# A change to a kernel

A Trainium2 kernel in raw Bass. Each change is traced through the code before it is run; then its result is given, and at the end why.

## The inputs

From the reference program:

~~~python
kernel_name = 'mk_gnn_resnorm_d4_gnn_r8_2cb5a8'
~~~

The reference program's inputs, by name, type and shape:

~~~text
x: float32 [6250, 128]
src: int32 [206250]
dst: int32 [206250]
edge_attr_64: float32 [206250, 64]
edge_type_3: int32 [206250]
edge_weight: float32 [206250]
node_type_3: int32 [6250]
L0_gnn_W_e: float32 [3, 128, 128]
L0_gnn_b_e: float32 [3, 128]
L0_gnn_W_n: float32 [3, 128, 512]
L0_gnn_b_n: float32 [3, 128]
L1_gnn_weight: float32 [128, 128]
L1_gnn_bias: float32 [128]
L3_gnn_weight: float32 [128, 128]
L3_gnn_weight_edge: float32 [64, 128]
L3_gnn_bias: float32 [128]
~~~

## The kernel

This version passes the check below. Parts that the changes do not touch are left out, as marked.

~~~python
from contextlib import ExitStack
import concourse.bass as bass
from concourse import mybir
F32 = mybir.dt.float32
I32 = mybir.dt.int32
I16 = mybir.dt.int16
BF16 = mybir.dt.bfloat16
ALU = mybir.AluOpType
ACT = mybir.ActivationFunctionType
AX = mybir.AxisListType
P = 128
N, E, D, T, FE = 6250, 206250, 128, 3, 64
NB = -(-N // P)
# ... lines 14 to 20 left out
C = EC + 1
# ... lines 22 to 42 left out
TT = 16
TU = 4
TG = TT // TU
HB = -(-C // TT)
CW = HB * TT
SLOTS = P
CHUNKS = -(-E // SLOTS)
JB = 13
CP = -(-CHUNKS // JB)
CL = JB * SLOTS
OVR = P * JB
assert CP * JB == CHUNKS and FRONT + CP * CL <= EROWS and CP * CL - E <= FILL
NO_ROW = OVR - 1
GB = JB + NB
BATCHES = P // TT
S2 = 2
# ... lines 59 to 64 stand in the diff
def in_steps(eng, n, body):
    body(0)
    with eng.Fori(1, n, 1) as i:
        body(i)
BB = 4
# ... lines 70 to 82 left out
def build(nc, x, src, dst, attr, etype, weight, ntype, w_e, b_e, w_n, b_n, w1, b1, w3, w3e, b3, out):
    ctx = ExitStack()
    with ctx:
        ctx.enter_context(nc.allow_non_contiguous_dma(reason="node types, leftover edges"))
        def sb(name, cols, dt=F32, rows=P):
            return ctx.enter_context(nc.sbuf_tensor(name, [rows, cols], dt))
        def sem(name):
            return ctx.enter_context(nc.semaphore(name))
        def sems(name, n):
            return [sem(f"{name}{i}") for i in range(n)]
        edge_fields = nc.dram_tensor("edge_fields", (EROWS, NF), F32, kind="Internal").ap()
# ... lines 94 to 100 stand in the diff
        support = nc.dram_tensor("support", (NP, D), F32, kind="Internal").ap()
        spill2 = nc.dram_tensor("spill2", (OVR, D), F32, kind="Internal").ap()
        spill3 = nc.dram_tensor("spill3", (OVR, D), F32, kind="Internal").ap()
        X = sb("X", NB * D)
        X3 = X[:, :].rearrange("p (b f) -> p b f", b=NB)
        wide_ident = sb("wide_ident", 3 * P)
        ident = wide_ident[:, P:2 * P]
        before = sb("before", P)
        ones = sb("ones", P)
        iota = sb("iota", T * P)
        weT = sb("weT", T * D)
        wnT = sb("wnT", (T + 1) * T * D)
        w1s = sb("w1s", D)
        w3s = sb("w3s", D)
        w3es = sb("w3es", D, rows=FE)
        w3ew = sb("w3ew", D, rows=FE)
        bnb = sb("bnb", T * D)
        b1b = sb("b1b", D)
        b3b = sb("b3b", D)
        ntype_i = sb("ntype_i", NB, I32)
        ntype_f = sb("ntype_f", NB)
        nmask = sb("nmask", T * NB)
        bucket_of = sb("bucket_of", NG, I32, rows=1)
        start_of = sb("start_of", NG, I32, rows=1)
        node0 = sb("node0", NG)
        is_sorted = sb("is_sorted", 2, I32, rows=1)
        small = sb("small", 20 * NB)
        degs = sb("degs", 6 * NB)
        indeg, outdeg, first_edge, next_edge, row_f, node_id = (degs[:, i * NB:(i + 1) * NB] for i in range(6))
# ... lines 130 to 135 stand in the diff
            assert at + n <= big_words, (at, n, big_words)
            return big[:, at:at + n], at + n
        def cut4(at, width):
            c, at = cut(at, Q * U * width)
            return c.rearrange("p (q u r) -> p q u r", q=Q, u=U), at
        psum = ctx.enter_context(nc.psum_tensor("psum", [P, 8 * 512], F32))
        ps = [psum[:, i * 512:(i + 1) * 512] for i in range(8)]
        Fc, at = cut(0, C * NF)
# ... lines 144 to 151 left out
        next_c, at = cut(at, C)
# ... lines 153 to 157 left out
        dbkt, sbkt, dloc, sloc = keys
# ... lines 159 to 170 left out
        lo_hot, hots_at = cut(hots_at + C, 2 * P * TT // 2)
        hi_hot, hots_at = cut(hots_at, 2 * NB * TT // 2)
        lo_hot = lo_hot.bitcast(BF16).rearrange("p (k g c t) -> p k g c t", k=2, g=TG, t=TU)
        hi_hot = hi_hot.bitcast(BF16).rearrange("p (k g c t) -> p k g c t", k=2, g=TG, t=TU)
        at = max(at, hots_at)
# ... lines 176 to 242 left out
        s_hist_mm = sem("s_hist_mm")
        TB = 4
        PAIRS = NB // 2
        DST_REST = HB - PAIRS * TB
        def hist_hot(dve, lo, hi, n, c0, sl):
            at_least(dve, s_hist_mm, n - 1)
            cols_ = bass.ds(c0, TT)
            dve.tensor_tensor(lo_hot[:, sl, :, :, :], ramps(0, P), along_t(lo[:, cols_], P), ALU.is_equal)
            dve.tensor_tensor(hi_hot[:, sl, :, :, :], ramps(0, NB), along_t(hi[:, cols_], NB),
                              ALU.is_equal).then_inc(s_hist_hot, 1)
        def hist_sum(pe, to, n, sl, opens=False, closes=False):
            pe.wait_ge(s_hist_hot, n + 1)
            for t in range(TT):
                last = pe.matmul(to, lo_hot[:, sl, t // TU, :, t % TU], hi_hot[:, sl, t // TU, :, t % TU], start=opens and t == 0,
                                 stop=closes and t == TT - 1)
            last.then_inc(s_hist_mm, 1)
        ramp3 = ramp[:, :].rearrange("p (c t) -> p c t", t=TU)
        def ramps(c0, c1):
            return ramp3[:, c0:c1, :].unsqueeze(1).to_broadcast([P, TG, c1 - c0, TU])
# ... lines 262 to 268 stand in the diff
                for col, a in ((src_i, src), (dst_i, dst), (typ_i, etype), (w_c, weight)):
                    sp.dma_start(col[:, 0:EC], a[0:MAIN].rearrange("(p c) -> p c", p=P)).then_inc(s_edges, 16)
                sp.dma_start(next_i[:, 0:EC], dst[1:MAIN + 1].rearrange("(p c) -> p c", p=P)).then_inc(s_edges, 16)
# ... lines 272 to 287 left out
            def _(pool):
# ... lines 289 to 291 left out
                pool.iota(iota[:, :], pattern=[[KT, T], [1, P]], base=0, channel_multiplier=0,
                          allow_small_or_imprecise_dtypes=True).then_inc(s_cst, 1)
                pool.iota(iota_g, pattern=[[1, NG]], base=0, channel_multiplier=0,
                          allow_small_or_imprecise_dtypes=True).then_inc(s_cst, 1)
                pool.iota(ramp3, pattern=[[1, P], [0, TU]], base=0, channel_multiplier=0,
# ... lines 297 to 302 stand in the diff
                pool.affine_select(out=before[:, :], in_=before[:, :], compare_op=ALU.is_gt, fill=0.0,
                                   base=0, pattern=[[1, P]], channel_multiplier=-1).then_inc(s_cst, 1)
                pool.iota(F3[:, 0:EC, ORIG], pattern=[[1, EC]], base=0, channel_multiplier=EC,
                          allow_small_or_imprecise_dtypes=True).then_inc(s_orig, 1)
                pool.iota(F3[:, EC:C, ORIG], pattern=[[1, 1]], base=MAIN, channel_multiplier=1,
                          allow_small_or_imprecise_dtypes=True).then_inc(s_orig, 1)
            @block.scalar
            def _(act):
# ... lines 311 to 315 left out
                act.dma_start(bnb[:, :], b_n.rearrange("t (o f) -> o (t f)", o=1).to_broadcast([P, T * D])).then_inc(s_w, 16)
                act.dma_start(b1b[:, :], b1.rearrange("(o f) -> o f", o=1).to_broadcast([P, D])).then_inc(s_w, 16)
                act.dma_start(b3b[:, :], b3.rearrange("(o f) -> o f", o=1).to_broadcast([P, D])).then_inc(s_w, 16)
# ... lines 319 to 322 left out
                act.copy(weT[:, :], ps[0][:, 0:T * D]).then_inc(s_wTe, 1)
                for c in range(T + 1):
                    act.wait_ge(s_wT, T + T * (c + 1))
                    act.copy(wnT[:, c * T * D:(c + 1) * T * D], ps[1 + c][:, 0:T * D]).then_inc(s_wTe, 1)
                act.wait_ge(s_wT, T + T * (T + 1) + 1)
                act.copy(w3eT[:, :], ps[5][:, 0:FE]).then_inc(s_wTe, 1)
                act.wait_ge(s_wT, T + T * (T + 1) + 2)
                act.copy(w3ew[:, :], ps[6][0:FE, 0:D]).then_inc(s_wTe, 1)
                act.wait_ge(s_x, 32)
            @block.tensor
            def _(pe):
# ... lines 334 to 345 left out
                def ins(i, more=TB):
                    for j in range(more):
                        hist_sum(pe, in_count, i * TB + j, j % 2, opens=isinstance(i, int) and i + j == 0,
                                 closes=isinstance(i, int) and i * TB + j == HB - 1)
# ... lines 350 to 370 left out
                def link(ins):
                    dve.wait_ge(made, do(ins))
                return n, do, link
            def place(dve, do, link, bkt, base, kinds):
                link(dve.memset(pos, float(OUTSIDE)))
                masked, scanned, picked = {}, {}, {}
                for b in range(kinds + 2):
                    if b < kinds:
                        if b >= 2:
                            dve.wait_ge(s_v1, picked[b - 2])
                        masked[b] = do(dve.tensor_scalar(masks[b % 2], bkt, float(b), None, ALU.is_equal))
                    if 1 <= b <= kinds:
                        dve.wait_ge(s_v1, masked[b - 1])
                        scanned[b - 1] = do(dve.tensor_tensor_scan(scans[(b - 1) % 2], masks[(b - 1) % 2], masks[(b - 1) % 2],
                                                                   base[:, b - 1:b], ALU.add, ALU.bypass))
# ... lines 386 to 388 left out
            def count(dve, do, link, bkt, kinds):
                last = [0, 0]
                for b in range(kinds):
                    at_least(dve, s_v1, last[b % 2])
                    last[b % 2] = do(dve.tensor_scalar(masks[b % 2], bkt, float(b), 0.0, ALU.is_equal, ALU.add,
                                                       accum_out=tots[:, b:b + 1]))
                dve.wait_ge(s_v1, max(last))
            steps_done = [0]
            @block.vector
            def _(dve):
# ... lines 399 to 444 left out
                dve.wait_ge(s_hist_mm, HB)
# ... lines 446 to 469 left out
                for j, (g0, g1) in enumerate(halves):
                    part, w = slice(g0, g1), g1 - g0
# ... lines 472 to 493 left out
        def layer_norm(dve, link, h3, sq3, ask_sqrt, before_x=lambda: None, summed=False):
# ... lines 495 to 513 left out
            def link(self, ins):
                self.n += 1
                ins.then_inc(self.v, 1)
                self.dve.wait_ge(self.v, self.n)
# ... lines 518 to 553 left out
        with nc.Block() as block:
# ... lines 555 to 573 left out
            def _(dve):
# ... lines 575 to 595 left out
                def places(k, kinds, bkt, base, shift):
                    dve.wait_ge(s_counted, 2 * k + 2)
                    link(dve.tensor_copy(tots[:, 0:kinds], ps[2 * k + 1][:, 0:kinds]))
                    link(dve.tensor_tensor_scan(base, tots[:, 0:kinds], tots[:, 0:kinds], 0.0, ALU.add, ALU.bypass))
                    link(dve.tensor_tensor(base, base, tots[:, 0:kinds], ALU.subtract))
                    link(dve.tensor_tensor(base, base, ps[2 * k][:, 0:kinds], ALU.add))
                    place(dve, do, link, bkt, base, kinds)
# ... lines 603 to 608 left out
                with dve.If(given == 0):
                    places(0, P, dloc[:, 0:C], bases1, -1)
                    def step(i):
                        for h in range(SQ):
                            at_least(dve, s_row[h], i * (16 * SU))
# ... lines 614 to 677 left out
        CF = (SLOTS + CL) * NF
        chunk_f, at = cut(0, CF)
        chunk3 = chunk_f.rearrange("p (e r) -> p e r", r=NF)
        GR = 4
        took, at = cut(at, GR * SLOTS * NF)
        took4 = took.rearrange("p (k e r) -> p k e r", k=GR, r=NF)
        valid, at = cut(at, 2 * SLOTS)
        sb_st, at = cut(at, 2 * SLOTS)
# ... lines 686 to 693 stand in the diff
        first_i = first_i.bitcast(I32)
        spill_f, at = cut(at, 4 * NB)
        s_blank = sem("s_blank")
        s_chunk = sem("s_chunk")
# ... lines 698 to 703 left out
        s_slot_e = sem("s_slot_e")
        s_slot_w = sem("s_slot_w")
# ... lines 706 to 708 left out
        def slots_of(n):
            if n < JB:
                return chunk3[:, SLOTS * (n + 1):SLOTS * (n + 2), :]
            return took4[:, (n - JB) % GR, :, :]
        def slots_here(eng, n):
            if n < JB:
# ... lines 715 to 722 stand in the diff
                sp.wait_ge(s_blank, 3)
                rows = edge_fields[FRONT:FRONT + CP * CL, :].rearrange("(p c) r -> p (c r)", p=CP)
                halo = edge_fields[0:CP * CL, :].rearrange("(p c) r -> p (c r)", p=CP)[:, 0:SLOTS * NF]
                for p0, p1 in ((0, CP // 16 * 16), (CP // 16 * 16, CP)):
                    sp.dma_start(chunk_f[p0:p1, SLOTS * NF:CF], rows[p0:p1, :]).then_inc(s_chunk, 16)
                    sp.dma_start(chunk_f[p0:p1, 0:SLOTS * NF], halo[p0:p1, :]).then_inc(s_chunk, 16)
                sp.wait_ge(s_same, 1)
                sp.dma_start(same_row[:, 0:CHUNKS].rearrange("o (p j) -> (o p) j", j=JB), same[0:CP, :]).then_inc(s_same_st, 16)
# ... lines 731 to 737 stand in the diff
                        sp.dma_start(typed_msgs[n * P:(n + 1) * P, :], mrows[n % 2]).then_inc(s_mst[n % 2], 16)
                sp.wait_ge(s_mst[0], 16 * (NB // 2 + 1))
                sp.wait_ge(s_mst[1], 16 * (NB // 2))
                sp.wait_ge(s_same_st, 32)
                for k in range(2):
                    sp.wait_ge(s_slot_st[k], 16 * (GB // 2))
            @block.gpsimd
            def _(pool):
                pool.wait_ge(s_first, 1)
                for b in range(NB):
# ... lines 748 to 752 left out
                    pool.indirect_dma_start(
                        out=took[:, (b % GR) * SLOTS * NF:(b % GR + 1) * SLOTS * NF], out_offset=None, in_=edge_fields,
# ... lines 755 to 758 left out
            def _(dve):
# ... lines 760 to 771 left out
                link(dve.tensor_scalar(last_i.bitcast(I32), last_i.bitcast(I32), SLOTS.bit_length() - 1, None, ALU.logical_shift_right))
                link(dve.tensor_copy(row_f, last_i.bitcast(I32)))
                link(dve.tensor_scalar(back, row_f, float(SLOTS), None, ALU.mult))
                link(dve.tensor_tensor(ok, back, first_edge, ALU.is_ge))
# ... lines 776 to 785 stand in the diff
                do(dve.tensor_tensor(same, heads[:, 1:JB + 1], heads[:, 0:JB], ALU.is_equal))
                dve.wait_ge(s_pick, n[0])
                dve.sem_inc(s_same, 1)
                def pick(n):
# ... lines 790 to 792 left out
                    at_least(dve, s_slot_T, n - 1)
                    ok = valid[:, k * SLOTS:(k + 1) * SLOTS]
                    if n < JB:
                        link(dve.tensor_tensor(ok, here[:, :, DST], chunk3[:, SLOTS * n:SLOTS * (n + 1), DST], ALU.is_equal))
                    else:
                        link(dve.tensor_scalar(ok, here[:, :, DST], node_id[:, n - JB:n - JB + 1], None, ALU.is_equal))
                    dve.scalar_tensor_tensor(sb_st[:, k * SLOTS:(k + 1) * SLOTS], here[:, :, SB], 1.0, ok,
                                             ALU.add, ALU.mult).then_inc(s_sb_st, 1)
                def split(n):
# ... lines 802 to 820 stand in the diff
                    k = n % 2
                    here = slots_of(n)
                    slots_here(act, n)
                    at_least(act, s_slot_T, n - 1)
                    act.copy(sl_st[:, k * SLOTS:(k + 1) * SLOTS], here[:, :, SLOC])
                    act.copy(w_st[:, k * SLOTS:(k + 1) * SLOTS], here[:, :, WGT]).then_inc(s_slw_st, 1)
                def store(n):
# ... lines 828 to 834 stand in the diff
                    act.copy(xTs[b % 2], ps[2 + b % 2][:, 0:P]).then_inc(s_xTe, 1)
                def message(b):
                    act.wait_ge(s_m, b + 1)
                    at_least(act, s_mst[b % 2], 16 * (b // 2))
                    act.activation(mrows[b % 2], ps[6 + b % 2][:, 0:T * D], ACT.Relu).then_inc(s_me, 1)
                for n in range(GB + 1):
                    if n < GB:
# ... lines 842 to 844 left out
                        if n - 1 < NB:
                            turned(n - 1)
                    if 2 <= n < NB + 2:
# ... lines 848 to 856 stand in the diff
                def message(b):
                    pe.wait_ge(s_xTe, b + 1)
# ... lines 859 to 865 stand in the diff
                        turn(n)
                    pe.wait_ge(s_sb_st, n + 1)
                    pe.wait_ge(s_slw_st, n + 1)
                    at_least(pe, s_slot_w, n - 1)
                    for r, st in enumerate((sl_st, sb_st, w_st)):
                        last = pe.transpose(ps[k][:, r * SLOTS:(r + 1) * SLOTS], st[:, k * SLOTS:(k + 1) * SLOTS], ident)
# ... lines 872 to 887 stand in the diff
        wadj_st = wadj_st.rearrange("p (k q s g) -> p k q s g", k=2, q=4, g=32)
        s_tab = sems("s_tab", 2)
        s_clear = sem("s_clear")
        s_hi_b = sem("s_hi_b")
        s_hot_b = sem("s_hot_b")
        s_mm_b = sem("s_mm_b")
        s_adj_e = sem("s_adj_e")
        s_wadj_st = sems("s_wadj_st", 2)
        s_adj_st = sems("s_adj_st", 2)
        NBATCH = GB * BATCHES
        def block_pairs(eng, body):
            body(0)
            with eng.Fori(1, GB // 2 - 1, 1) as i:
# ... lines 901 to 912 stand in the diff
                        sp.dma_start(adj[bass.ds(i * (2 * P) + k * P, P), :],
                                     adj_st[:, k, :, :].rearrange("p s g -> p (s g)")).then_inc(s_adj_st[k], 16)
                        for h in range(4):
                            sp.dma_start(wadj[bass.ds(i * (8 * P) + (k * 4 + h) * P, P), :].rearrange("(q p) x -> p q x", q=4),
                                         wadj_st[h * 32:(h + 1) * 32, k, :, :, :].rearrange("p q s g -> p q (s g)")
# ... lines 918 to 924 stand in the diff
                    sp.wait_ge(s_wadj_st[k], 64 * (GB // 2))
                    sp.wait_ge(s_adj_st[k], 16 * (GB // 2))
            @block.vector
            def _(dve):
                dve.memset(psum[:, :], 0.0).then_inc(s_clear, 1)
                def body(i):
                    for k in range(2):
# ... lines 932 to 948 stand in the diff
                def body(i):
                    for k in range(2):
                        for b in range(BATCHES):
                            n = i * (2 * BATCHES) + (k * BATCHES + b)
                            q = b % 2
# ... lines 954 to 965 stand in the diff
            def _(act):
                def body(i):
                    for k in range(2):
                        at_least(act, s_adj_st[k], i * 16)
# ... lines 970 to 979 stand in the diff
        sum_e, at = cut(at, NB * P)
        fld4, at = cut4(at, NF)
        fld4i = fld4.bitcast(I32)
        rel, at = cut(at, 2 * Q * U)
        rel3 = rel.rearrange("p (k q u) -> p k q u", k=2, q=Q)
        got4, at = cut4(at, D)
        hot4, at = cut4(at, T * P)
        hotd, at = cut(at, LAG * U * P)
        hotd4 = hotd.rearrange("p (q u r) -> p q u r", q=LAG, u=U)
        feat4, at = cut4(at, FE)
        e_sums = nc.dram_tensor("e_sums", (FE, NB * P), F32, kind="Internal").ap()
# ... lines 991 to 1002 left out
        def slot_free(eng, done, g):
            at_least(eng, done, g + (1 - Q))
# ... lines 1005 to 1011 left out
        def two_steps(eng, engine, table, first, second):
            def step(g0):
                peeled = isinstance(g0, int) and g0 == 0
# ... lines 1015 to 1027 left out
        def in_order(tiles):
            return iota[:, 0:P].unsqueeze(1).to_broadcast([P, tiles, P])
        def hot_of(col, tiles):
            return col.unsqueeze(2).to_broadcast([P, tiles, P])
        with nc.Block() as block:
# ... lines 1033 to 1060 left out
            def _(dve):
# ... lines 1062 to 1064 left out
                def one_hot(g, g0, h):
# ... lines 1066 to 1068 left out
                    dve.tensor_scalar(rel3[:, 0, h, :], fld4[:, h, :, KEY], first, None, ALU.subtract).then_inc(s_rel, 1)
                    dve.tensor_scalar(rel3[:, 1, h, :], fld4[:, h, :, DST], first, None, ALU.subtract).then_inc(s_rel, 1)
                    dve.wait_ge(s_rel, g * 2 + 1)
                    for u in range(U):
                        dve.tensor_scalar(hot4[:, h, u, :], iota[:, :], rel3[:, 0, h, u:u + 1], None, ALU.is_equal)
                    dve.wait_ge(s_rel, g * 2 + 2)
                    at_least(dve, s_mm, g + (1 - LAG))
                    dve.tensor_tensor(hotd4[:, h % LAG, :, :], in_order(U), hot_of(rel3[:, 1, h, :], U), ALU.is_equal).then_inc(s_hot, 1)
                def add(g, h, b):
                    dve.wait_ge(s_mm, g + 1)
                    at_least(dve, s_acc, g)
                    to = acc[:, bass.ds(b * (T * P), T * P)]
                    dve.tensor_tensor(to, ps[h][:, 0:T * P], to, ALU.add)
                    to = sum_e[0:FE, bass.ds(b * P, P)]
                    dve.tensor_tensor(to, ps[h][0:FE, T * P:(T + 1) * P], to, ALU.add).then_inc(s_acc, 1)
                two_steps(dve, mybir.EngineType.DVE, bucket_of, one_hot, add)
            @block.tensor
            def _(pe):
                def step(g0):
                    for h in range(Q):
# ... lines 1089 to 1095 left out
                        for u in range(U):
                            last = pe.matmul(ps[h][:, 0:T * P], got4[:, h, u, :], hot4[:, h, u, :],
                                             start=(u == 0), stop=(u == U - 1))
                        last.then_inc(s_mm, 1)
                in_groups(pe, step)
        sq4, S = (cut(i * NB * D, NB * D)[0] for i in range(2))
# ... lines 1102 to 1114 left out
        with nc.Block() as block:
# ... lines 1116 to 1132 left out
            def _(act):
                def batch(i, n):
# ... lines 1135 to 1137 left out
                    for k in range(n):
                        at_least(act, s_o4, i * BB + (k + 1 - BB))
                        act.copy(acc_st[k], acc[:, bass.ds(i * (BB * T * P) + k * (T * P), T * P)]).then_inc(s_as4, 1)
                    for k in range(n):
                        act.wait_ge(s_xT4, i * BB + (k + 1))
                        act.copy(xTs4[k], ps[k][:, 0:P]).then_inc(s_xTe4, 1)
                in_batches(act, batch)
            @block.vector
            def _(dve):
                chain.on(dve)
                chain.link(dve.tensor_scalar(h4, X[:, :], 2.0, None, ALU.mult))
                def batch(i, n):
                    for k in range(n):
                        h_b = h4[:, bass.ds(i * (BB * D) + k * D, D)]
                        for t in range(2 * T):
# ... lines 1153 to 1156 left out
                            to = {"accum_out": sm(0)[:, bass.ds(i * BB + k, 1)]} if t == 2 * T - 1 else {}
                            dve.scalar_tensor_tensor(h_b, row, nmask[:, bass.ds(i * BB + (k + (t % T) * NB), 1)], h_b,
                                                     ALU.mult, ALU.add, **to).then_inc(s_h4, 1)
# ... lines 1160 to 1168 left out
        with nc.Block() as block:
            @block.vector
            def _(dve):
# ... lines 1172 to 1174 left out
                n2, norm, z, lo, hi, ser, sel, t0 = (sm(i) for i in range(3, 11))
# ... lines 1176 to 1237 left out
            def _(act):
                chain.answer(act, 0, before_products[0])
                act.wait_ge(s_x1, 1)
                def batch(i, n):
                    for k in range(n):
                        at_least(act, s_xT5, i * BB + (k + 1 - BB))
                        act.copy(xst4[k], X[:, bass.ds(i * (BB * D) + k * D, D)]).then_inc(s_xs5, 1)
                    for k in range(n):
                        act.wait_ge(s_xT5, i * BB + (k + 1))
                        act.copy(xTs4[k], ps[k][:, 0:P]).then_inc(s_xTe5, 1)
                    for k in range(n):
                        act.wait_ge(s_o5, i * BB + (k + 1))
                        act.copy(S[:, bass.ds(i * (BB * D) + k * D, D)], ps[BB + k][:, 0:D]).then_inc(s_S5, 1)
# ... lines 1251 to 1266 left out
        S_over, at = cut(2 * NB * D, JB * D)
        RW, RT = 4, 2
        wring, at = cut(at, RW * HROW)
        wring = wring.rearrange("p (k x) -> p k x", k=RW)
        turned, at = cut(at, RT * HROW)
# ... lines 1272 to 1290 left out
        with nc.Block() as block:
# ... lines 1292 to 1312 left out
            def _(pe):
                for s in range(S2):
                    for m, j in enumerate(blocks7):
# ... lines 1316 to 1320 left out
                        for c, (q, b0, b1) in enumerate(parts7):
                            if s and m == 0:
                                evicted(pe, s - 1, c)
                            last = pe.matmul(ps[c][:, 0:(b1 - b0) * 32], rows, turned[:, n % RT, q * QROW + b0 * 32:q * QROW + b1 * 32],
                                             start=(m == 0), stop=(m == GB - 1))
                        last.then_inc(s_mm7, 1)
# ... lines 1327 to 1334 left out
            def _(act):
                for s in range(S2):
                    act.wait_ge(s_mm7, (s + 1) * GB)
                    for c in range(0, 8, 2):
                        spread_out(act.copy, s, c).then_inc(s_ev7_a, 1)
                for b in range(0, NB, QUAD):
                    n = min(QUAD, NB - b)
                    act.wait_ge(s_turn7, b + n)
                    act.copy(agg_st[:, b * D:(b + n) * D], ps[b // QUAD % 4][:, 0:n * P]).then_inc(s_agg7, 1)
            @block.vector
            def _(dve):
                def take(s):
                    dve.wait_ge(s_mm7, (s + 1) * GB)
# ... lines 1348 to 1394 left out
        CB = 4
# ... lines 1396 to 1401 left out
        terms_, at = cut(0, 3 * NB * D // 2)
        terms_ = terms_.bitcast(BF16).rearrange("p (k x) -> p k x", k=3)
        ring_a, at = cut(at, RA * CB * PW // 2)
        ring_a = ring_a.bitcast(BF16).rearrange("p (k j x) -> p k j x", k=RA, j=CB)
        over_T, at = cut(at, OVR)
        over_S, at = cut(at, OVR)
        same_b, at = cut(at, OVR)
        gained, at = cut(at, NB * D)
        flat, at = cut(at, NB * D)
        prim, at = cut(at, 2 * CB * P)
# ... lines 1412 to 1424 left out
        def load_adjacency(sp, v):
            sp.dma_start(same_b, same_row.to_broadcast([P, OVR])).then_inc(d_same, 16)
# ... lines 1427 to 1434 left out
        def split_first(act, v, rows):
            for r in range(PIECES):
# ... lines 1437 to 1439 left out
                act.copy(terms_[:, 0, here], rows[:, here]).then_inc(d_term_a, 1)
        def split_rest(dve, v, rows, scratch, scaled):
            for r in range(PIECES):
                here = slice(r * PB * D, (r + 1) * PB * D)
                step = 2 if scaled else 1
                if scaled:
                    dve.tensor_tensor(wide(rows)[:, r * PB:(r + 1) * PB, :], X3[:, r * PB:(r + 1) * PB, :],
                                      dinv[:, r * PB:(r + 1) * PB].unsqueeze(2).to_broadcast([P, PB, D]), ALU.mult).then_inc(d_term_v, 1)
                dve.wait_ge(d_term_a, v * PIECES + r + 1)
                dve.tensor_tensor(scratch[:, here], rows[:, here], terms_[:, 0, here], ALU.subtract).then_inc(d_term_v, 1)
# ... lines 1450 to 1452 left out
                dve.tensor_tensor(terms_[:, 2, here], scratch[:, here], terms_[:, 1, here], ALU.subtract).then_inc(d_terms, 1)
        def multiply(pe, v, c):
            blocks = chunk_blocks[c]
            for r in range(PIECES):
# ... lines 1457 to 1462 left out
                for s in range(PB):
                    b = r * PB + s
                    for k in range(3):
                        last = pe.matmul(ps[c % 2][:, 0:len(blocks) * P], terms_[:, k, b * D:(b + 1) * D],
                                         ring_a[:, m % RA, 0:len(blocks), s * P:(s + 1) * P],
                                         start=(b == 0 and k == 0), stop=(b == NB - 1 and k == 2))
                last.then_inc(d_piece, 1)
        def keep(act, v, c, to_prim):
# ... lines 1471 to 1474 left out
            last = None
            if over:
                last = act.copy(over_T.rearrange("p (k j) -> p j k", j=JB)[:, over[0]:over[-1] + 1, :],
                                ps[c % 2][:, 0:len(over) * P].rearrange("p (j k) -> p j k", k=P))
            if plain:
                last = act.copy(to_prim(c, plain), ps[c % 2][:, len(over) * P:len(blocks) * P])
            last.then_inc(d_kept, 1)
# ... lines 1482 to 1486 left out
        def turn_over(pe, v, by):
            pe.wait_ge(d_scan, v + 1)
            for j in range(JB):
                last = pe.matmul(ps[4 + j // CB][:, j % CB * P:(j % CB + 1) * P], over_S[:, j * P:(j + 1) * P], by, start=True, stop=True)
            last.then_inc(d_over, 1)
        def store_over(act, v, table):
            act.wait_ge(d_over, v + 1)
            for j in range(0, JB, CB):
                n = min(CB, JB - j)
                act.copy(over_R[:, j * D:(j + n) * D], ps[4 + j // CB][:, 0:n * D]).then_inc(d_over_e, 1)
# ... lines 1497 to 1507 left out
        with nc.Block() as block:
# ... lines 1509 to 1515 left out
            def _(pe):
                def turn(c):
                    plain = [j for j in chunk_blocks[c] if j >= JB]
                    if plain:
                        pe.wait_ge(d_kept, c + 1)
                        at_least(pe, d_back, c - SPILLED - 1)
                        for i, j in enumerate(plain):
                            last = pe.transpose(ps[2 + c % 2][:, i * P:(i + 1) * P],
                                                prim[:, (c % 2 * CB + i) * P:(c % 2 * CB + i + 1) * P], ident)
                        last.then_inc(d_turn, 1)
# ... lines 1526 to 1591 left out
        e_rows, at = cut(0, NB * P)
        h12, at = cut(at, NB * D)
# ... lines 1594 to 1603 left out
        with nc.Block() as block:
            @block.tensor
            def _(pe):
                pe.wait_ge(s_e_rows, 16)
                for b in range(NB):
                    to = ps[b % 8][:, 0:D]
                    at_least(pe, s_a12, b - 7)
                    pe.matmul(to, flat[:, b * P:(b + 1) * P], w3s[:, :], start=True, stop=False)
                    pe.matmul(to, e_rows[0:FE, b * P:(b + 1) * P], w3ew[:, :], start=False, stop=True).then_inc(s_o12, 1)
# ... lines 1613 to 1661 left out
~~~

## The check

Each version is built for the chip and then run in the instruction-level simulator with its race detector on. The run must end, and the outputs must be finite and agree with the reference within bounds. A version can fail by a data race, a semaphore race, a deadlock, NaN or inf, wrong values, a read of memory that it has not written, or a refusal by the build. The simulator fills memory that was never written with NaN and refuses most reads of bytes that still belong to an earlier tile.

## Change 1, to the kernel above

~~~diff
--- before.py
+++ after.py
@@ -59,6 +59,7 @@
 AROW = NB * P
 QROW = NB * 32
 HROW = AROW // S2
+NE = NB + NB % 2
 def at_least(eng, sem, value):
     if not isinstance(value, int) or value > 0:
         eng.wait_ge(sem, value)
@@ -94,7 +95,7 @@
         edge_feats = nc.dram_tensor("edge_feats", (EROWS, FE), F32, kind="Internal").ap()
         by_place = nc.dram_tensor("by_place", (BROWS, NF), F32, kind="Internal").ap()
         typed_msgs = nc.dram_tensor("typed_msgs", (NP, T * D), F32, kind="Internal").ap()
-        slot_tabs = nc.dram_tensor("slot_tabs", (GB * P, 5 * SLOTS), BF16, kind="Internal").ap()
+        slot_tabs = nc.dram_tensor("slot_tabs", (GB * P, 2 * 5 * SLOTS), BF16, kind="Internal").ap()
         adj = nc.dram_tensor("adj", (GB * P, AROW), BF16, kind="Internal").ap()
         wadj = nc.dram_tensor("wadj", (GB * 4 * P, QROW), F32, kind="Internal").ap()
         same_row = nc.dram_tensor("same_row", (1, OVR), F32, kind="Internal").ap()
@@ -130,6 +131,7 @@
         spill_row = sb("spill_row", NB, I32)
         owner = sb("owner", JB, I32)
         ramp = sb("ramp", P * TU, BF16)
+        line = sb("line", P + NE, BF16)
         big_words = (nc.sbuf_bytes_remaining // 4) // 16 * 16 - 64
         big = sb("big", big_words)
         def cut(at, n):
@@ -262,7 +264,6 @@
         def along_t(v, n):
             return v.rearrange("p (g t) -> p g t", t=TU).unsqueeze(2).to_broadcast([P, TG, n, TU])
         in_count = ps[5][:, 0:NB]
-        out_count = ps[5][:, 64:64 + NB]
         with nc.Block() as block:
             @block.sync
             def _(sp):
@@ -297,6 +298,10 @@
                           allow_small_or_imprecise_dtypes=True).then_inc(s_cst, 1)
                 pool.iota(node_id, pattern=[[P, NB]], base=0, channel_multiplier=1,
                           allow_small_or_imprecise_dtypes=True).then_inc(s_cst, 1)
+                pool.iota(line[:, 0:P], pattern=[[1, P]], base=0, channel_multiplier=0,
+                          allow_small_or_imprecise_dtypes=True)
+                pool.iota(line[:, P:P + NE], pattern=[[1, NE]], base=1, channel_multiplier=0,
+                          allow_small_or_imprecise_dtypes=True)
                 pool.wait_ge(s_cst, 7)
                 pool.affine_select(out=ident, in_=ident, compare_op=ALU.not_equal, fill=1.0,
                                    base=0, pattern=[[-1, P]], channel_multiplier=1).then_inc(s_cst, 1)
@@ -686,8 +691,8 @@
         sl_st, at = cut(at, 2 * SLOTS)
         w_st, at = cut(at, 2 * SLOTS)
         w_rest, at = cut(at, 2 * SLOTS)
-        tabs, at = cut(at, 2 * 5 * SLOTS // 2)
-        tabs = tabs.bitcast(BF16).rearrange("p (k r g) -> p k r g", k=2, r=5)
+        tabs, at = cut(at, 2 * 5 * SLOTS)
+        tabs = tabs.bitcast(BF16).rearrange("p (k r g c) -> p k r g c", k=2, r=5, c=2)
         same, at = cut(at, JB)
         zeros, at = cut(at, OVR - CHUNKS)
         first_i, at = cut(at, NB)
@@ -715,8 +720,6 @@
                 eng.wait_ge(s_chunk, 16 * 4)
             else:
                 eng.wait_ge(s_took[(n - JB) % GR], 16 * ((n - JB) // GR + 1))
-        AHEAD = 44
-        shares = [(AHEAD + (HB - AHEAD) * n // GB, AHEAD + (HB - AHEAD) * (n + 1) // GB) for n in range(GB)]
         with nc.Block() as block:
             @block.sync
             def _(sp):
@@ -731,7 +734,7 @@
                 sp.dma_start(same_row[:, CHUNKS:OVR], zeros[0:1, :]).then_inc(s_same_st, 16)
                 for n in range(GB):
                     sp.wait_ge(s_slot_w, n + 1)
-                    sp.dma_start(slot_tabs[n * P:(n + 1) * P, :], tabs[:, n % 2, :, :].rearrange("p r g -> p (r g)")
+                    sp.dma_start(slot_tabs[n * P:(n + 1) * P, :], tabs[:, n % 2, :, :, :].rearrange("p r g c -> p (r g c)")
                                  ).then_inc(s_slot_st[n % 2], 16)
                     if n < NB:
                         sp.wait_ge(s_me, n + 1)
@@ -776,10 +779,6 @@
                 link(dve.tensor_scalar(row_f, row_f, -float(NO_ROW), None, ALU.add))
                 link(dve.tensor_tensor(row_f, row_f, ok, ALU.mult))
                 link(dve.tensor_scalar(spill_row[:, :], row_f, float(NO_ROW), None, ALU.add))
-                def outs(j0, j1):
-                    for j in range(j0, j1):
-                        hist_hot(dve, sloc, sbkt, HB + j, j * TT, (HB + j) % 2)
-                outs(0, AHEAD)
                 dve.wait_ge(s_chunk, 16 * 4)
                 heads = chunk_f.rearrange("p (j e r) -> p j e r", j=JB + 1, r=NF)[:, :, 0, DST]
                 do(dve.tensor_copy(owner[:, :], heads[:, 1:JB + 1]))
@@ -802,19 +801,17 @@
                     k = n % 2
                     w = ps[k][:, 2 * SLOTS:3 * SLOTS]
                     rest = w_rest[:, k * SLOTS:(k + 1) * SLOTS]
-                    part = [tabs[:, k, r, :] for r in (2, 3, 4)]
+                    part = [tabs[:, k, r, :, :] for r in (2, 3, 4)]
+                    rest2 = rest.unsqueeze(2).to_broadcast([P, SLOTS, 2])
                     dve.wait_ge(s_slot_e, n + 1)
-                    link(dve.tensor_tensor(rest, w, part[0], ALU.subtract))
-                    link(dve.tensor_copy(part[1], rest))
-                    dve.tensor_tensor(part[2], rest, part[1], ALU.subtract).then_inc(s_slot_w, 1)
+                    link(dve.tensor_tensor(rest, w, part[0][:, :, 0], ALU.subtract))
+                    link(dve.tensor_copy(part[1], rest2))
+                    dve.tensor_tensor(part[2], rest2, part[1], ALU.subtract).then_inc(s_slot_w, 1)
                 for n in range(GB + 1):
                     if n < GB:
                         pick(n)
-                        outs(*shares[n])
                     if n >= 1:
                         split(n - 1)
-                dve.wait_ge(s_hist_mm, 2 * HB)
-                link(dve.tensor_copy(outdeg, out_count))
             @block.scalar
             def _(act):
                 def pick(n):
@@ -828,7 +825,8 @@
                     k = n % 2
                     act.wait_ge(s_slot_T, n + 1)
                     at_least(act, s_slot_st[k], 16 * (n // 2))
-                    act.copy(tabs[:, k, 0:3, :], ps[k][:, 0:3 * SLOTS].rearrange("p (r g) -> p r g", r=3)).then_inc(s_slot_e, 1)
+                    act.copy(tabs[:, k, 0:3, :, :].rearrange("p r g c -> p (r g) c"),
+                             ps[k][:, 0:3 * SLOTS].unsqueeze(2).to_broadcast([P, 3 * SLOTS, 2])).then_inc(s_slot_e, 1)
                 def turned(b):
                     act.wait_ge(s_xT, b + 1)
                     at_least(act, s_m, b - 1)
@@ -848,9 +846,6 @@
                         message(n - 2)
             @block.tensor
             def _(pe):
-                def outs(j0, j1):
-                    for j in range(j0, j1):
-                        hist_sum(pe, out_count, HB + j, (HB + j) % 2, opens=j == 0, closes=j == HB - 1)
                 def turn(b):
                     at_least(pe, s_xTe, b - 1)
                     pe.transpose(ps[2 + b % 2][:, 0:P], X[:, b * D:(b + 1) * D], ident).then_inc(s_xT, 1)
@@ -859,7 +854,6 @@
                     at_least(pe, s_me, b - 1)
                     pe.matmul(ps[6 + b % 2][:, 0:T * D], xTs[b % 2], weT[:, :], start=True, stop=False)
                     pe.matmul(ps[6 + b % 2][:, 0:T * D], ones[0:1, :], be_row[:, :], start=False, stop=True).then_inc(s_m, 1)
-                outs(0, AHEAD)
                 for n in range(GB):
                     k = n % 2
                     if n < NB:
@@ -872,16 +866,21 @@
                     last.then_inc(s_slot_T, 1)
                     if 1 <= n < NB + 1:
                         message(n - 1)
-                    outs(*shares[n])
-        tab, at = cut(0, 2 * 5 * SLOTS // 2)
-        tab = tab.bitcast(BF16).rearrange("p (k r g) -> p k r g", k=2, r=5)
+        tab, at = cut(0, 2 * 5 * SLOTS)
+        tab = tab.bitcast(BF16).rearrange("p (k r g c) -> p k r g c", k=2, r=5, c=2)
         def hots(at, n):
             c, at = cut(at, 2 * n * TT // 2)
-            return c.bitcast(BF16).rearrange("p (k g c t) -> p k g c t", k=2, g=TG, t=TU), at
+            return c.bitcast(BF16).rearrange("p (k t c) -> p k t c", k=2, t=TT), at
         lo_b, at = hots(at, P)
-        hi_b, at = hots(at, 2 * NB)
-        w2_b, at = hots(at, NB)
-        w3_b, at = hots(at, NB)
+        hi_b, at = hots(at, 2 * NE)
+        w2_b, at = hots(at, NE)
+        w3_b, at = hots(at, NE)
+        def in_pairs(hot):
+            return hot.rearrange("p t (c r) -> p t c r", r=2)
+        def ramp_to(c0, n):
+            return line[:, c0:c0 + n].rearrange("p (c r) -> p c r", r=2).unsqueeze(1).to_broadcast([P, TT, n // 2, 2])
+        def along_slots(pairs, n):
+            return pairs.unsqueeze(2).to_broadcast([P, TT, n // 2, 2])
         adj_st, at = cut(at, 2 * AROW // 2)
         adj_st = adj_st.bitcast(BF16).rearrange("p (k s g) -> p k s g", k=2, g=P)
         wadj_st, at = cut(at, 2 * AROW)
@@ -901,12 +900,19 @@
                 body(i)
             body(GB // 2 - 1)
         def made_in(q):
-            return psum[:, q * 2048:(q + 1) * 2048].rearrange("p (t c) -> p t c", c=P)
+            banks = psum[:, q * 3 * 512:(q + 1) * 3 * 512].rearrange("p (b z) -> p b z", b=3)
+            return banks[:, :, 0:5 * 2 * NE].rearrange("p b (t c) -> p b t c", t=5)
+        def last_in(q):
+            return ps[6][:, q * 2 * NE:(q + 1) * 2 * NE]
+        sources = ps[7][:, 0:NB]
+        def evict(act, to, q, c0):
+            act.copy(to[:, :, 0:TT - 1].rearrange("p s (b t) -> p s b t", b=3), made_in(q)[:, :, :, c0:c0 + NB].rearrange("p b t s -> p s b t"))
+            return act.copy(to[:, :, TT - 1], last_in(q)[:, c0:c0 + NB])
         with nc.Block() as block:
             @block.sync
             def _(sp):
                 for k in range(2):
-                    sp.dma_start(tab[:, k, :, :].rearrange("p r g -> p (r g)"), slot_tabs[k * P:(k + 1) * P, :]).then_inc(s_tab[k], 16)
+                    sp.dma_start(tab[:, k, :, :, :].rearrange("p r g c -> p (r g c)"), slot_tabs[k * P:(k + 1) * P, :]).then_inc(s_tab[k], 16)
                 def body(i):
                     for k in range(2):
                         sp.wait_ge(s_adj_e, i * (2 * BATCHES) + (k + 1) * BATCHES)
@@ -918,7 +924,7 @@
                                          ).then_inc(s_wadj_st[k], 16)
                         if not (isinstance(i, int) and i == GB // 2 - 1):
                             sp.wait_ge(s_hot_b, i * (2 * BATCHES) + (k + 1) * BATCHES)
-                            sp.dma_start(tab[:, k, :, :].rearrange("p r g -> p (r g)"),
+                            sp.dma_start(tab[:, k, :, :, :].rearrange("p r g c -> p (r g c)"),
                                          slot_tabs[bass.ds(i * (2 * P) + (k + 2) * P, P), :]).then_inc(s_tab[k], 16)
                 block_pairs(sp, body)
                 for k in range(2):
@@ -932,17 +938,20 @@
                         for b in range(BATCHES):
                             n = i * (2 * BATCHES) + (k * BATCHES + b)
                             q = b % 2
-                            sl, sbk, w1_, w2_, w3_ = (tab[:, k, r, b * TT:(b + 1) * TT] for r in range(5))
+                            sl, sbk, w1_, w2_, w3_ = (tab[:, k, r, b * TT:(b + 1) * TT, :] for r in range(5))
                             dve.wait_ge(s_tab[k], i * 16 + 16)
                             at_least(dve, s_mm_b, n - 1)
-                            hi = hi_b[:, q, :, 0:NB, :]
-                            dve.tensor_tensor(hi, ramps(1, NB + 1), along_t(sbk, NB), ALU.is_equal).then_inc(s_hi_b, 1)
-                            dve.tensor_tensor(lo_b[:, q, :, :, :], ramps(0, P), along_t(sl, P), ALU.is_equal)
+                            hi = in_pairs(hi_b[:, q, :, 0:NE])
+                            dve.tensor_tensor(hi, ramp_to(P, NE), along_slots(sbk, NE), ALU.is_equal).then_inc(s_hi_b, 1)
+                            dve.tensor_tensor(in_pairs(lo_b[:, q, :, :]), ramp_to(0, P), along_slots(sl, P), ALU.is_equal)
                             dve.wait_ge(s_hi_b, n + 1)
-                            dve.tensor_tensor(hi_b[:, q, :, NB:2 * NB, :], hi, along_t(w1_, NB), ALU.mult)
-                            dve.tensor_tensor(w2_b[:, q, :, :, :], hi, along_t(w2_, NB), ALU.mult)
-                            dve.tensor_tensor(w3_b[:, q, :, :, :], hi, along_t(w3_, NB), ALU.mult).then_inc(s_hot_b, 1)
+                            dve.tensor_tensor(in_pairs(hi_b[:, q, :, NE:2 * NE]), hi, along_slots(w1_, NE), ALU.mult)
+                            dve.tensor_tensor(in_pairs(w2_b[:, q, :, :]), hi, along_slots(w2_, NE), ALU.mult)
+                            dve.tensor_tensor(in_pairs(w3_b[:, q, :, :]), hi, along_slots(w3_, NE), ALU.mult).then_inc(s_hot_b, 1)
                 block_pairs(dve, body)
+                dve.wait_ge(s_mm_b, NBATCH)
+                dve.tensor_copy(outdeg, sources).then_inc(s_clear, 1)
+                dve.wait_ge(s_clear, 2)
             @block.tensor
             def _(pe):
                 pe.wait_ge(s_clear, 1)
@@ -954,12 +963,14 @@
                             pe.wait_ge(s_hot_b, n + 1)
                             at_least(pe, s_adj_e, n - 1)
                             for t in range(TT):
-                                to = made_in(q)[:, t, :]
-                                g, u = t // TU, t % TU
-                                lo = lo_b[:, q, g, :, u]
-                                pe.matmul(to[:, 0:2 * NB], lo, hi_b[:, q, g, :, u], start=True, stop=False)
-                                pe.matmul(to[:, NB:2 * NB], lo, w2_b[:, q, g, :, u], start=False, stop=False)
-                                last = pe.matmul(to[:, NB:2 * NB], lo, w3_b[:, q, g, :, u], start=False, stop=True)
+                                to = made_in(q)[:, t // 5, t % 5, :] if t < TT - 1 else last_in(q)
+                                lo = lo_b[:, q, t, :]
+                                pe.matmul(sources, lo, hi_b[:, q, t, 0:NB],
+                                          start=isinstance(n, int) and n == 0 and t == 0,
+                                          stop=isinstance(n, int) and n == NBATCH - 1 and t == TT - 1)
+                                pe.matmul(to, lo, hi_b[:, q, t, :], start=True, stop=False)
+                                pe.matmul(to[:, NE:2 * NE], lo, w2_b[:, q, t, :], start=False, stop=False)
+                                last = pe.matmul(to[:, NE:2 * NE], lo, w3_b[:, q, t, :], start=False, stop=True)
                             last.then_inc(s_mm_b, 1)
                 block_pairs(pe, body)
             @block.scalar
@@ -970,10 +981,8 @@
                         at_least(act, s_wadj_st[k], i * 64)
                         for b in range(BATCHES):
                             act.wait_ge(s_mm_b, i * (2 * BATCHES) + (k * BATCHES + b + 1))
-                            act.copy(adj_st[:, k, :, b * TT:(b + 1) * TT],
-                                     made_in(b % 2)[:, :, 0:NB].rearrange("p t s -> p s t"))
-                            act.copy(wadj_st[:, k, b // 2, :, b % 2 * TT:(b % 2 + 1) * TT],
-                                     made_in(b % 2)[:, :, NB:2 * NB].rearrange("p t s -> p s t")).then_inc(s_adj_e, 1)
+                            evict(act, adj_st[:, k, :, b * TT:(b + 1) * TT], b % 2, 0)
+                            evict(act, wadj_st[:, k, b // 2, :, b % 2 * TT:(b % 2 + 1) * TT], b % 2, NE).then_inc(s_adj_e, 1)
                 block_pairs(act, body)
         LAG = Q // 2
         acc, at = cut(0, NB * T * P)
~~~

### Trace

1. The hunks, in order.
- `NE = NB + NB % 2`: NB = 49, so NE = 50.
- `slot_tabs`: rows go from 640 to 1280 BF16.
- `line`: new SBUF, 178 BF16, taken before `big`.
- `out_count` in bank 5 is removed.
- Two Pool iotas fill `line`, without increments.
- `tabs` is doubled with an inner axis c = 2.
- `AHEAD`/`shares`, the DVE and PE `outs`, and the old `outdeg` copy are removed.
- The store DMA, `split` and the ACT `store` take the pair axis.
- `tab`, `lo_b`, `hi_b`, `w2_b` and `w3_b` get new layouts, with helpers.
- `made_in` takes banks 0-2 or 3-5, `last_in` bank 6, `sources` bank 7; `evict` is new.
- The adjacency DVE, PE and ACT bodies change; `outdeg` is copied at the end of that block on `s_clear`.

2. Is `line` written in full before its first read? `line[:, 0:P]` receives 0..127 and `line[:, P:P + NE]` receives 1..50, all exact in BF16. The reader is the DVE two `nc.Block()`s later. Neither iota increments a semaphore, but the same queue afterwards runs `affine_select(...).then_inc(s_cst, 1)`, and each Pool core takes its share of the instructions in turn. The count in `pool.wait_ge(s_cst, 7)` is unaltered because the new iotas add nothing to it. The code that closes a Block is not printed. No fault is visible here.

3. Does removing the source histogram strand a wait? The first block ends its use with `dve.wait_ge(s_hist_mm, HB)`, fed by the HB destination batches. The removed part held both sides of batches HB to 2·HB-1: `hist_hot` on DVE, `hist_sum` on PE, and `dve.wait_ge(s_hist_mm, 2 * HB)`. Producer, consumer and waiter go together. `pick` and `split` wait on other semaphores, so this closes.

4. Are the paired tables well formed? ACT writes `tabs[:, k, 0:3, :, :]` merged to [128, 384, 2], from 384 fp32 of `ps[k]` broadcast by two. `split` takes `part[0][:, :, 0]`, a [128, 128] view of step 2, matching `w` and `rest`. Then `part[1]` and `part[2]` are [128, 128, 2], matching `rest2`. The linked copy precedes the read of `part[1]`. The tensor_tensor reading `w` has one PSUM input. Each DMA row is 5·128·2 = 1280 elements on both sides. At n = 0, 1, 2 the slots are 0, 1, 0, and ACT waits `at_least(act, s_slot_st[k], 16 * (n // 2))`, 16 at n = 2. This closes.

5. Do the hot tables have matching shapes? For `hi`: [128, 16, 25, 2]; `ramp_to(P, 50)`: [128, 16, 25, 2]; `along_slots(sbk, 50)`: the same. For lo, 64 pairs on all three. Each has three free dimensions, as had the old [128, TG, n, TU]. All inputs start at partition 0. `hi_b` holds 100 columns per t: 50 hot and 50 weighted. `dve.wait_ge(s_hi_b, n + 1)` precedes the multiplications. The extra column compares with 50, while a real bucket plus one reaches only 49. It stays zero.

6. Is reuse of the hot buffers ordered? Batch n on DVE waits for `s_mm_b` n-1, so at n = 2 batch 0's matmuls are done. The four matmuls per t precede `last.then_inc(s_mm_b, 1)`, so the added `sources` read is covered too.

7. Does `sources` accumulate properly? Body(0) gives integer n = 0 and start at t = 0; Fori trips have a non-integer n and no start; the last body has i = 30, n = 30·16 + 8 + 7 = 495 = 62·8-1 and stop at t = 15. Only `sources` uses bank 7, so no other start clears its written bits. The Trainium skill's PSUM page says a starting matmul clears the bits of the whole bank it writes.

8. Are the counts the out-degrees? `pick` writes (SB + 1)·ok, so an invalid slot gives 0 and meets no ramp value. A node's first 128 edges are accepted by `node_id`; later ones by equality with the edge 128 places back. Each edge counts once, if filler rows are rejected. Their fill lines are left out, but `NO_ROW` = 1663 serves as the row for nodes without spill, consistent with blank rows giving nothing. The result [128, 49] matches `outdeg`. DVE waits `s_mm_b` 496, then copies and waits `s_clear` 2; the PE's earlier wait for 1 can only be met by the memset.

9. Are the outputs in bounds? `made_in` takes 500 of each bank's 512 words; a tile at t % 5 = 4 ends at 500. `evict` copies [128, 49, 3, 5] to [128, 49, 3, 5], then the sixteenth column. The weighted half starts at NE = 50. The adjacency block's space is about 1280 + 2048 + 1600 + 1600 + 6272 + 12544 = 25344 words, below the later block's 12544 + 1664 + 12544 + 6272 = 33024. `line` itself takes only 356 bytes. Every other block's total cannot be formed from the printed lines.

10. What orders PE and ACT in bank 6? Here `last_in(0)` is `ps[6][:, 0:100]` and `last_in(1)` is `ps[6][:, 100:200]`: one 2 KiB bank, all four quadrants. PE waits `at_least(pe, s_adj_e, n - 1)`.
- n = 0: PE writes bank 6 words 0-99 at t = 15 and raises `s_mm_b` to 1.
- ACT waits for 1 and reads words 0-99, through `to[:, :, TT - 1]` copies at c0 = 0 and 50.
- n = 1: PE waits for `s_adj_e` ≥ 0, which is no wait, plus `s_hot_b` 2. Its t = 15 then writes words 100-199 of the same bank. Nothing requires ACT's eviction of batch 0 to be over.
- n = 2: PE waits for `s_adj_e` 1, which orders batch 0's eviction but not batch 1's reads of words 100-199.
- n = 495: PE waits for 494, so batch 494's eviction may still run.
The bytes are disjoint, but the PSUM page states that a TensorE write and a ScalarE read of one bank and quadrant collide even at disjoint columns, and must be guarded by bank.

11. Could a wait elsewhere order that pair? `s_hot_b` for batch 1 comes from DVE, whose waits are `s_tab`, `s_mm_b` and its own `s_hi_b`, none raised by ACT. The sync engine's `s_adj_e` wait concerns whole blocks of eight batches. So the pair stays unordered. Timing softens it: PE reaches t = 15 only after 60 matmuls, about when or after ACT's four copies end. The old `made_in` kept q = 0 in banks 0-3 and q = 1 in banks 4-7, so this exposure is new.

12. Weighing: shapes, counts and accumulation close. The remaining fault is the shared bank 6 between alternating batches, unordered from n = 1 on. A bank-level ordering check would meet it first; a check by bytes or by actual overlap could let it through. The forecast is a race over PSUM bank 6, held with moderate confidence.

Verdict before the run: it fails with a data race (chance of passing: 46 in 100).

### Result

The version failed with a data race.

~~~text
PsumBankConflict: PSUM bank conflict (core 0): PE WRITE(psum) and the earlier Activation READ(psum) both use PSUM bank 6, partitions 0-31, and nothing orders them: the earlier instruction is Activation instruction #309 and engine PE is only synchronized with Activation instructions through #305.
Prior Instruction I-9576 : ACT TensorCopy out=[dt.float32@big_set+12815:[[38224, 128], [32, 49]]] in=[dt.float32@psum_set+3122:[[4096, 128], [1, 49]]]  update:S[s_adj_e]++1
Current Instruction I-6488 :  PE Matmult out=[dt.float32@psum_set+3172:[[4096, 128], [1, 100]]] in=[dt.bfloat16@big_set+9756:[[76448, 128], [1, 100]], dt.bfloat16@big_set+6528:[[76448, 128], [1, 128]]] start_tensor_calc=True stop_tensor_calc=False tile_size=(128, 128) tile_position=(0, 0) 
~~~

## Trying a fix

Steps 10 and 11 found this fault. The PE write at `psum_set+3172` is `last_in(1)`, words 100-199 of bank 6. The Activation read at 3122 is batch 0's weighted `last_in(0)` copy, #309. PE is synchronized only through #305, before batch 0's four copies.

~~~diff
--- before.py
+++ after.py
@@ -964,4 +964,6 @@
                             at_least(pe, s_adj_e, n - 1)
                             for t in range(TT):
+                                if t == TT - 1:
+                                    at_least(pe, s_adj_e, n)
                                 to = made_in(q)[:, t // 5, t % 5, :] if t < TT - 1 else last_in(q)
                                 lo = lo_b[:, q, t, :]
~~~

Before each batch's bank 6 write, PE now waits for `s_adj_e` n, so the previous batch's last copy is over; that copy needs only `s_mm_b` n, already raised, so no cycle arises. ACT's increment for batch n follows this wait through `s_mm_b`. Tiles 0-14 keep their alternating banks under the old wait. The remaining risk is a hidden fault in the Fori trips, the unflagged `sources` accumulation, the out-degree values or a later block's space. Chance of passing: 83 in 100.

The patched version passed the check.

The pass confirms that waiting for `s_adj_e` n before tile 15 cures the bank 6 race; the patched version was not run on a chip. Tiles 0-14 keep their overlap with the previous eviction. Tile 15, its `sources` matmul included, gives its overlap up. The try said that the previous batch's last copy needs only `s_mm_b` n. ACT also waits for `s_adj_st` and `s_wadj_st` before each block of eight batches but the first two. Those stores follow evictions of earlier blocks, so there is still no cycle. The Fori trips, the `sources` counts and the space that the forecast doubted also passed.

## Why change 1 failed

The rule is in the message and in the Trainium skill's PSUM page: guard by bank × quadrant, since a TensorE write colliding with a ScalarE read errs even at disjoint columns. Before the change, each parity of batch had four whole banks, so `at_least(pe, s_adj_e, n - 1)` was enough. A chip is harmed whenever the two accesses overlap in time; how often is not run.

The trace in hindsight. The forecast was right. Step 10 decided it, with the bank, the PE write's columns and the missing wait; step 11 ruled out another order. Step 10 gives ACT's reads as words 0-99 and 100-199, but each copy takes 49 of 50 columns: for batch 0 they are words 0-48 and 50-98, for batch 1 words 100-148 and 150-198. The shared bank is unaffected. A count in step 2 is also false: the printed code opens two Blocks between the one that fills `line` and the adjacency block, so the reader is at least three `nc.Block()`s later, not two; nothing in the verdict rests on it. Recounted, the 60 matmuls before t = 15 (15 tiles of four), the 25344 words, n = 495 and the wait of 494 hold. Step 11's timing remark, "about when or after ACT's four copies end", is an estimate without a measurement. Steps 2 and 8 leaned on left-out lines: the end of the Block and the fill rows. The result settles that the checker orders by bank, the doubt left in step 12. The patched version keeps the `sources` accumulation and its start and stop conditions, which supports step 7 in the simulator.

To carry over. When a double-buffered PSUM layout is repacked, check whether any bank × quadrant holds pieces of both buffers. Where one does, a wait that lets the producer run one batch ahead is not enough, even at disjoint columns: either separate the pieces or order the two engines' accesses there, as the patch does.
